# A change to a kernel

A Trainium2 kernel in raw Bass. Each change is traced through the code before it is run; then its result is given, and at the end why.

## The inputs

From the reference program:

~~~python
kernel_name = 'mk_gnn_ffn_d1_gnn_r8_0b0455'
~~~

The reference program's inputs, by name, type and shape:

~~~text
x: float32 [1250, 768]
src: int32 [20000]
dst: int32 [20000]
L0_gnn_W_fc: float32 [64, 64]
L0_gnn_attn_l: float32 [12, 64]
L0_gnn_attn_r: float32 [12, 64]
L0_gnn_W_res: float32 [64, 64]
L0_ffn_gate_w: float32 [32, 768]
L0_ffn_W1: float32 [32, 768, 256]
L0_ffn_b1: float32 [32, 256]
L0_ffn_W2: float32 [32, 256, 256]
L0_ffn_b2: float32 [32, 256]
L0_ffn_W3: float32 [32, 256, 256]
L0_ffn_b3: float32 [32, 256]
L0_ffn_Wl: float32 [32, 256, 768]
L0_ffn_bl: float32 [32, 768]
~~~

## The kernel

This version passes the check below. Parts that the changes do not touch are left out, as marked.

~~~python
from contextlib import ExitStack
import concourse.bass as bass
from concourse import mybir
ALU = mybir.AluOpType
ACT = mybir.ActivationFunctionType
AX = mybir.AxisListType
F32 = mybir.dt.float32
BF16 = mybir.dt.bfloat16
F16 = mybir.dt.float16
I32 = mybir.dt.int32
U32 = mybir.dt.uint32
RMAX = bass.bass_isa.ReduceOp.max
P = 128
SLOPE = 0.2
LN_EPS = 1e-5
GSIZE = 2
WIN = 48
CRING = 8
WSTEP = CRING // GSIZE
WRING = 2
SRING = 4
ACAST = 6
BIAS1 = 6
NEG = 4
WSLOTS = 4
MAX_RANGE = 80.0
MAX_COUNT = 256.0
FAR = 8192.0
class Chain:
    def __init__(self, eng, sem):
        self.eng, self.sem, self.n = eng, sem, 0
    def link(self, ins):
        ins.then_inc(self.sem, 1)
        self.n = self.n + 1
        self.eng.wait_ge(self.sem, self.n)
def at_col(a, i):
    return a[:, i:i + 1] if isinstance(i, int) else a[:, bass.ds(i, 1)]
def at_mid(a, i):
    return a[:, i] if isinstance(i, int) else a[:, bass.ds(i, 1)].squeeze(1)
def run(eng, n, body, chain=None, links=0, first=False):
    n0 = chain.n if chain else 0
    if first:
        body(0, False)
    with eng.Fori(int(first), n - 1) as q:
        if chain:
            chain.n = n0 + q * links
        body(q, False)
    if chain:
        chain.n = n0 + (n - 1) * links
    body(n - 1, True)
def gnn_moe_kernel(nc, x, src, dst, W_fc, attn_l, attn_r, W_res, gate_w,
                   W1, b1, W2, b2, W3, b3, Wl, bl, out, h2_dram, y_dram, res_dram):
    N, F = x.shape
    H, D = attn_l.shape
    E = src.shape[0]
    NX, _, HID = W1.shape
    NT = -(-N // P)
    NP = NT * P
    LAST = N - (NT - 1) * P
    C6 = F // P
    HC = HID // P
    ET = E // P
    EREM = E - ET * P
    ETP = 160
    ET1 = ETP - P
    NG = ETP // GSIZE
    CW = NP + WIN
    KW = NT * WIN
    D1 = D + 1
    ITS = [(0, NT // 2), (NT // 2, NT)]
    PART = NT // 2 * P
    MORE = -(-N // WIN)
    OT = 2 * N // P
    assert NT == 10 and F == 768 and H == 12 and D == 64 and NX == 32 and HID == 256
    with ExitStack() as ctx:
        def sb(name, shape, dt=F32):
            return ctx.enter_context(nc.sbuf_tensor(name, shape, dt))
        def sem(name):
            return ctx.enter_context(nc.semaphore(name))
        banks = [ctx.enter_context(nc.psum_tensor(f"bank{i}", [P, 512], F32)) for i in range(6)]
        duo = ctx.enter_context(nc.psum_tensor("duo", [P, 2, 512], F32))
        ft = sb("ft", [P, NT * H * D1])
        xp_mem = sb("xp_mem", [P, 2 * 1950 + 1300])
# ... lines 84 to 94 left out
        cbf = cbf_mem[:, :].bitcast(BF16).rearrange("p (t n) -> p t n", t=NT)
# ... lines 96 to 102 left out
        mask, nmask = [], []
        off = 0
        for lo, hi in ITS:
# ... lines 106 to 110 left out
        def bias_bank(t, i):
            return banks[(1 + 2 * (t % 3) + i) % 6][:, 0:F // 2]
# ... lines 113 to 123 left out
        YR = 4
        ypair = [agg[:, 2 * F * i:2 * F * (i + 1)] for i in range(YR)]
        xres = [[ft[:, F * (4 + 2 * k + i):F * (5 + 2 * k + i)] for i in range(2)] for k in range(2)]
        def carve(mem, at_float, shape, dt=F32, parts=P):
            n = 1
            for d in shape:
                n *= d
            a = mem[0:parts, at_float:at_float + n]
            if dt != F32:
                a = a.bitcast(dt)
            if len(shape) > 1:
                names = "abcd"[:len(shape)]
                a = a.rearrange(f"p ({' '.join(names)}) -> p {' '.join(names)}",
                                **{c: d for c, d in zip(names[:-1], shape)})
            return a
# ... lines 139 to 184 left out
        before = sb("before", [P, P], BF16)
# ... lines 186 to 201 left out
        a12 = sb("a12", [P, NT, 2 * H])
# ... lines 203 to 221 left out
        a2b = sb("a2b", [P, NP])
# ... lines 223 to 239 left out
        slot_g = sb("slot_g", [P, NX], I32)
        gi = [sb(f"gi{i}", [P, 1], I32) for i in range(WSLOTS)]
        so = [sb(f"so{i}", [P, 1], I32) for i in range(2)]
        (const_ready, pool_chain, dve_chain, edges_zeroed, edges_in, gnnw_zeroed, gnnw_in, small_in,
         edges_float, edges_turned, lo_ready, lo_spread, key_ready, oha_ready, ohb_ready, window_done,
         window_added, counts_ready, bd_turned, bd_ready, bda_done, bda_ready, var1_ready, sd1_ready, var2_ready, sd2_ready, h_ready, h_turned, hT_ready,
         ft_done, ft_ready, res_copied, red_ready, allr_ready, fa_ready, e_made, e_ready, a2_turned, a2T_ready,
         small_turned, smallT_ready, a2m_ready, a2_spread, a2b_ready, compared, mask_ready, x_made, hi_ready,
         rest_made, mid_ready, xp_ready, sums_done, t2_ready, sums_added, x1_ready, h2_ready, h2_turned,
         h2T_ready, logits_done, logits_read, ex_in, ex_lg, ex_made, ex_ready, m_ready, rank_done, gm_ready, gm_turned,
         gmT_ready, sl_ready, slots_done, slots_ready, bias_done, base_ready, xg_zeroed, xg_turned, xgT_a,
         xgT_d, l1_done, g1_ready, l2_done, g2_ready, l3_done, z_ready, l4a_done, l4_done, ya_ready,
         yd_ready, gathers_begun, scatters_begun, neg_ready, ft_free, rden_ready, scaled, maxed, maxed_index, counts_added, counts_zeroed, const2_ready, far_ready, far_all_ready, flag1_ready, more_step, flag2_ready, wide_step, attention_done, rank_max_ready, rank_all_ready, flag3_ready, extra_step, ex_in_w, ex_in_x, ex_out,
         sum_ready, out_done) = [sem(n) for n in (
             "const_ready pool_chain dve_chain edges_zeroed edges_in gnnw_zeroed gnnw_in small_in "
             "edges_float edges_turned lo_ready lo_spread key_ready oha_ready ohb_ready window_done "
             "window_added counts_ready bd_turned bd_ready bda_done bda_ready var1_ready sd1_ready var2_ready sd2_ready h_ready h_turned hT_ready "
             "ft_done ft_ready res_copied red_ready allr_ready fa_ready e_made e_ready a2_turned a2T_ready "
             "small_turned smallT_ready a2m_ready a2_spread a2b_ready compared mask_ready x_made hi_ready "
             "rest_made mid_ready xp_ready sums_done t2_ready sums_added x1_ready h2_ready h2_turned "
             "h2T_ready logits_done logits_read ex_in ex_lg ex_made ex_ready m_ready rank_done gm_ready gm_turned "
             "gmT_ready sl_ready slots_done slots_ready bias_done base_ready xg_zeroed xg_turned xgT_a "
             "xgT_d l1_done g1_ready l2_done g2_ready l3_done z_ready l4a_done l4_done ya_ready "
             "yd_ready gathers_begun scatters_begun neg_ready ft_free rden_ready scaled maxed maxed_index counts_added counts_zeroed const2_ready far_ready far_all_ready flag1_ready more_step flag2_ready wide_step attention_done rank_max_ready rank_all_ready flag3_ready extra_step ex_in_w ex_in_x ex_out "
             "sum_ready out_done").split()]
        x_in = [sem(f"x_in{i}") for i in range(2)]
        res_out = [sem(f"res_out{i}") for i in range(2)]
        xr_in = [sem(f"xr_in{i}") for i in range(2)]
        h2_out = [sem(f"h2_out{i}") for i in range(2)]
        w_in = [sem(f"w_in{i}") for i in range(WSLOTS)]
        xg_in = [sem(f"xg_in{i}") for i in range(WSLOTS)]
        y_out = [sem(f"y_out{i}") for i in range(2)]
        ypair_in = [sem(f"ypair_in{i}") for i in range(YR)]
        MK = 8 + 5 * NG
        WH = 17
        W0, WT = 4, 6 + WH * H
        XS = 58
        X0, XK = XS + 4 * 2 * NT + 5, 20
        block = ctx.enter_context(nc.Block())
        def rows(t):
            return LAST if t == NT - 1 else P
        def chunks(a, c):
            n = a.shape[-1] // P
            return a.rearrange("p (q c) -> p c q", c=n)[:, c, :]
        @block.sync
        def _(sp):
# ... lines 286 to 316 left out
            def load_expert(e, s):
                for tile, w in ((w1s, W1), (w2s, W2), (w3s, W3), (wls, Wl)):
                    w_e = w[e] if isinstance(e, int) else w[bass.ds(e, 1), :, :].squeeze(0)
                    sp.dma_start(tile[s].rearrange("p c m -> p (c m)"),
                                 w_e.rearrange("(p c) m -> p (c m)", p=P)).then_inc(w_in[s], 16)
            sp.wait_ge(smallT_ready, 2)
            load_expert(0, 0)
            for i in range(2):
                sp.wait_ge(res_out[i], 16 * (NT // 2))
            sp.wait_ge(ft_free, 1)
            for t in range(NT + 1):
                if t == 2:
                    sp.wait_ge(attention_done, 1)
                if t >= 2:
                    sp.wait_ge(x1_ready, t - 1)
# ... lines 332 to 371 left out
        def _(pool):
# ... lines 373 to 408 left out
            def parts(h, s):
                pool.wait_ge(xp_ready, h + 1)
                for b in range(2):
                    g.tensor_tensor(x12[:, :, b, :], at_mid(ft4.rearrange("p t h e -> p h t e"), h),
                                    at_mid(e12[:, b].rearrange("p t h -> p h t"), h).unsqueeze(2)
                                    .broadcast_to([P, NT, D1]), ALU.mult).then_inc(x_made, 1)
                pool.wait_ge(hi_ready, h + 1)
                g.tensor_tensor(x12, x12, xp[s][:, :, 0], ALU.subtract).then_inc(rest_made, 1)
                pool.wait_ge(mid_ready, h + 1)
                g.tensor_tensor(xp[s][:, :, 2], x12, xp[s][:, :, 1], ALU.subtract).then_inc(xp_ready, 1)
# ... lines 419 to 428 left out
            pool.sem_inc(ft_free, 1)
            pool.wait_ge(rden_ready, 1)
            with pool.Fori(0, NT) as t:
                g.tensor_tensor(at_mid(base, t).rearrange("p (h e) -> p h e", h=H), at_mid(agg4, t)[:, :, 0:D],
                                at_mid(rden, t).unsqueeze(2).broadcast_to([P, H, D]), ALU.mult)\
                    .then_inc(scaled, 1)
            for i in range(2):
                pool.wait_ge(h2_out[i], 16 * (NT // 2))
# ... lines 437 to 443 left out
            def gather(e, b):
                ch.link(g.tensor_copy(gi[b][:, :], at_col(slot_g, e)))
                pool.sem_inc(gathers_begun, 1)
                g.indirect_dma_start(xg[b], None, h2_dram, bass.IndirectOffsetOnAxis(gi[b][:, 0:1], 0),
                                     bounds_check=token_bound, oob_is_err=False).then_inc(xg_in[b], 16)
            def scatter(e, b):
                ch.link(g.tensor_copy(so[b][:, :], at_col(slot_s, e)))
                pool.wait_ge(ya_ready, e + 1)
                pool.wait_ge(yd_ready, e + 1)
                pool.sem_inc(scatters_begun, 1)
                g.indirect_dma_start(y_dram, bass.IndirectOffsetOnAxis(so[b][:, 0:1], 0), ys[b], None,
                                     bounds_check=row_bound, oob_is_err=False).then_inc(y_out[b], 16)
            for s in range(WSLOTS):
                gather(s, s)
            def group(q, last):
                for s in range(WSLOTS):
                    e = q * WSLOTS + s
                    if not last:
                        pool.wait_ge(xg_turned, e + 1)
                        gather(e + WSLOTS, s)
                    pool.wait_ge(y_out[s % 2], q * 32 + 16 * (s // 2))
                    scatter(e, s % 2)
            pool.wait_ge(rank_max_ready, 1)
            g.partition_all_reduce(rank_all[:, :], rank_max[:, :], P, RMAX).then_inc(rank_all_ready, 1)
            run(pool, NX // WSLOTS, group, ch, 2 * WSLOTS, first=True)
            pool.wait_ge(flag3_ready, 1)
            with pool.If(pool.value_load(flags[0:1, 2:3]) > 0):
                g.iota(iota_o, pattern=[[1, OT]], base=0, channel_multiplier=0,
                       allow_small_or_imprecise_dtypes=True).then_inc(extra_step, 1)
                pool.wait_ge(y_out[0], NX // 2 * 16)
                with pool.Fori(0, OT) as j:
                    pool.wait_ge(extra_step, j * XK + (X0 + 1))
                    g.tensor_copy(gi[0][:, :], at_col(ov_g, j)).then_inc(extra_step, 1)
                    pool.wait_ge(extra_step, j * XK + (X0 + 2))
                    g.tensor_copy(so[0][:, :], at_col(ov_s, j)).then_inc(extra_step, 1)
                    pool.wait_ge(extra_step, j * XK + (X0 + 3))
                    pool.sem_inc(gathers_begun, 1)
                    g.indirect_dma_start(xg[0], None, h2_dram, bass.IndirectOffsetOnAxis(gi[0][:, 0:1], 0),
                                         bounds_check=token_bound, oob_is_err=False).then_inc(ex_in_x, 16)
                    pool.wait_ge(extra_step, j * XK + (X0 + XK - 1))
                    pool.sem_inc(scatters_begun, 1)
                    g.indirect_dma_start(y_dram, bass.IndirectOffsetOnAxis(so[0][:, 0:1], 0), ys[0], None,
                                         bounds_check=row_bound, oob_is_err=False).then_inc(ex_out, 16)
                    pool.wait_ge(ex_out, j * 16 + 16)
                    pool.sem_inc(extra_step, 2)
        @block.vector
        def _(dve):
            v = nc.vector
            ch = Chain(dve, dve_chain)
            link = ch.link
            dve.sem_inc(window_added, WRING)
            dve.sem_inc(compared, 2 * NT)
            dve.sem_inc(sums_added, SRING)
            dve.wait_ge(edges_in, 16 * 6)
            v.tensor_copy(edges_f[:, 0:2, :], edges[:, 0:2, :]).then_inc(edges_float, 1)
            v.tensor_copy(edges_f[0:ET1, 2:4, :], edges[0:ET1, 2:4, :]).then_inc(edges_float, 1)
            dve.wait_ge(edges_float, 2)
            v.tensor_reduce(tmin[:, 0:1], edges_f[:, 1, :], AX.X, ALU.min).then_inc(edges_float, 1)
            v.tensor_reduce(tmin[0:ET1, 1:2], edges_f[0:ET1, 3, :], AX.X, ALU.min).then_inc(edges_float, 1)
            dve.wait_ge(edges_turned, 1)
            link(v.tensor_copy(lo_row[0:1, :], banks[1][0:1, 0:ETP]))
            link(v.tensor_reduce(lo_min[0:1, :], lo_row[0:1, :].rearrange("p (g k) -> p g k", k=GSIZE),
                                 AX.X, ALU.min))
            v.tensor_copy(lo_int[0:1, :], lo_min[0:1, :]).then_inc(lo_ready, 1)
# ... lines 508 to 518 left out
            link(v.scalar_tensor_tensor(key[:, :], jt_f[:, :], float(WIN), dd[:, :], ALU.mult, ALU.add))
            v.tensor_reduce(far[:, :], pen[:, :], AX.X, ALU.max).then_inc(far_ready, 1)
            v.tensor_tensor(key[:, :], key[:, :], pen[:, :], ALU.add).then_inc(key_ready, 1)
            dve.wait_ge(bd_turned, 1)
# ... lines 523 to 528 left out
            dve.wait_ge(const_ready, 1)
            def one_hot_rows(q, part):
                n = CRING // 2
                r0 = part * n
                dve.wait_ge(window_done, q * WSTEP + (part + 1) * (WSTEP // 2))
                v.tensor_tensor(oha[:, r0:r0 + n, :], iota_p[:, :].unsqueeze(1).broadcast_to([P, n, P]),
                                (jp_h[:, q * CRING + r0:q * CRING + r0 + n] if isinstance(q, int) else
                                 jp_h[:, bass.ds(q * CRING + r0, n)]).unsqueeze(2).broadcast_to([P, n, P]),
                                ALU.is_equal).then_inc(oha_ready, n)
            def one_hot_columns(q, part, i):
                r = part * CRING // 2 + i
                v.tensor_scalar(ohb[:, r, :], iota_k[:, :], at_col(key, q * CRING + r), None,
                                ALU.is_equal).then_inc(ohb_ready, 1)
            def add_window(q, part, i):
                w = part * WSTEP // 2 + i
                gq = q * WSTEP + w
                lo = dve.value_load(at_col(lo_int[0:1, :], gq), min_val=0, max_val=N - 1)
                dve.wait_ge(window_done, gq + (WSTEP + 1))
                dve.wait_ge(window_added, gq + WRING)
                v.tensor_tensor(c32[:, :, bass.ds(lo, WIN)], c32[:, :, bass.ds(lo, WIN)],
                                banks[w % WRING][:, 0:KW].rearrange("p (t n) -> p t n", t=NT), ALU.add)\
                    .then_inc(window_added, 1)
# ... lines 551 to 564 left out
            def norm(t, xin, hout, var_ready, sd_ready, done, meanwhile=None):
                for i in range(2):
                    link(v.bn_stats(bns[:, i, :], xin[:, i * F // 2:(i + 1) * F // 2]))
                dve.wait_ge(done, t)
                link(v.bn_aggr(mv[:, :], bns[:, :, :]))
                v.tensor_scalar(ve[:, :], mv[:, 1:2], LN_EPS, None, ALU.add).then_inc(var_ready, 1)
                if meanwhile:
                    meanwhile()
                dve.wait_ge(sd_ready, t + 1)
                link(v.reciprocal(rstd[:, :], sd[:, :]))
                v.tensor_scalar(hout, xin, mv[:, 0:1], rstd[:, 0:1], ALU.subtract, ALU.mult).then_inc(done, 1)
            def norm1(t, s, q):
                dve.wait_ge(x_in[s], q * 16 + 16)
                dve.wait_ge(h_turned, t + 1)
                norm(t, xt[s], ht[s], var1_ready, sd1_ready, h_ready)
            def copy_sums(t):
                s = t % 2
                if t >= 2:
                    dve.wait_ge(res_out[s], t // 2 * 16)
                dve.wait_ge(ft_done, t * 2 + 2)
                v.tensor_copy(rt[s][:, 0:512], banks[4][:, :]).then_inc(res_copied, 1)
                v.tensor_copy(rt[s][:, 512:F], banks[5][:, 0:F - 512]).then_inc(res_copied, 1)
                v.tensor_copy(a12[:, t], banks[5][:, 256:256 + 2 * H]).then_inc(res_copied, 1)
# ... lines 588 to 592 left out
            QT = ETP // CRING // NT
# ... lines 594 to 607 left out
            dve.wait_ge(window_added, NG + WRING)
            dve.wait_ge(far_all_ready, 1)
            v.tensor_copy(flags[0:1, 0:1], far_all[0:1, :]).then_inc(flag1_ready, 1)
            dve.wait_ge(flag1_ready, 1)
            with dve.If(dve.value_load(flags[0:1, 0:1]) > 0):
                with dve.Fori(0, MORE) as p_:
                    n = p_ * MK
                    for i, make in enumerate((
# ... lines 616 to 623 left out
                            lambda: v.tensor_tensor(key[:, :], key[:, :], pen, ALU.add))):
                        dve.wait_ge(more_step, n + (i + 1))
                        make().then_inc(more_step, 1)
                    with dve.Fori(0, NG) as gq:
                        m = n + gq * 5
                        dve.wait_ge(more_step, m + 9)
                        v.tensor_tensor(oha[:, 0:GSIZE, :], iota_p[:, :].unsqueeze(1).broadcast_to([P, GSIZE, P]),
                                        jp_h[:, bass.ds(gq * GSIZE, GSIZE)].unsqueeze(2)
                                        .broadcast_to([P, GSIZE, P]), ALU.is_equal).then_inc(more_step, 1)
                        for r in range(GSIZE):
                            v.tensor_scalar(ohb[:, r, :], iota_k[:, :], at_col(key, gq * GSIZE + r), None,
                                            ALU.is_equal).then_inc(more_step, 1)
                        lo = dve.value_load(at_col(lo_int[0:1, :], gq), min_val=0, max_val=N)
                        dve.wait_ge(more_step, m + 13)
                        v.tensor_tensor(c32[:, :, bass.ds(lo, WIN)], c32[:, :, bass.ds(lo, WIN)],
                                        banks[0][:, 0:KW].rearrange("p (t n) -> p t n", t=NT), ALU.add)\
                            .then_inc(more_step, 1)
                dve.wait_ge(more_step, 1 + MORE * MK)
            dve.sem_inc(counts_added, 1)
            dve.wait_ge(res_copied, 3 * NT)
            v.tensor_reduce(red[:, 0:1], a12[:, :, 0:H], AX.XY, ALU.max).then_inc(red_ready, 1)
            link(v.tensor_scalar(na1[:, :, :], a12[:, :, 0:H], -1.0, None, ALU.mult))
            v.tensor_reduce(red[:, 1:2], na1[:, :, :], AX.XY, ALU.max).then_inc(red_ready, 1)
            v.tensor_reduce(degree[:, ACAST:NT], c32[:, ACAST:NT, 0:NP], AX.X, ALU.add)\
                .then_inc(counts_ready, NT - ACAST)
# ... lines 649 to 652 left out
            link(v.tensor_scalar(fa[:, 0], sA[:, :, :], 1.0 - SLOPE, 0.0, ALU.mult, ALU.min))
            v.tensor_scalar(fa[:, 1], sA[:, :, :], SLOPE - 1.0, 0.0, ALU.mult, ALU.min).then_inc(fa_ready, 1)
            v.tensor_copy(cbf[:, ACAST:NT, :], c32[:, ACAST:NT, 0:NP]).then_inc(counts_ready, 1)
            dve.wait_ge(small_turned, 1)
            v.tensor_copy(gateT[:, :, :], banks[3][:, 0:C6 * NX].rearrange("p (c n) -> p c n", c=C6))\
# ... lines 658 to 660 left out
            dve.wait_ge(counts_ready, NT + 1)
            v.tensor_reduce(red[:, 2:3], degree[:, :], AX.X, ALU.max).then_inc(red_ready, 1)
            dve.wait_ge(allr_ready, 2)
            link(v.tensor_tensor(flag_f[:, 0:1], allr[0:1, 0:1], allr[0:1, 1:2], ALU.add))
            link(v.tensor_scalar(flag_f[:, 1:2], flag_f[:, 0:1], MAX_RANGE, None, ALU.is_gt))
            link(v.tensor_scalar(flag_f[:, 2:3], allr[0:1, 2:3], MAX_COUNT, None, ALU.is_gt))
            link(v.tensor_tensor(flag_f[:, 3:4], flag_f[:, 1:2], flag_f[:, 2:3], ALU.max))
            v.tensor_copy(flags[0:1, 1:2], flag_f[:, 3:4]).then_inc(flag2_ready, 1)
            dve.wait_ge(flag2_ready, 1)
            dve.wait_ge(e_ready, 1)
            for i in range(2):
                dve.wait_ge(res_out[i], 16 * (NT // 2))
            def masks(h, i, add):
                lo, hi = ITS[i]
                dve.wait_ge(a2b_ready, h * 4 + (2 if i == 0 else 4))
                dve.wait_ge(sums_done, h * NT + (ITS[0][1] if i == 0 else NT))
                for jt in range(NT):
                    v.scalar_tensor_tensor(mask[i][:, jt, :], a2b[:, lo * P:hi * P], at_col(na1[:, jt, :], h),
                                           cbf[:, jt, lo * P:hi * P], ALU.is_ge, ALU.mult).then_inc(compared, 1)
                    if jt in (4, 7, 9):
                        add((4, 7, 9).index(jt))
                dve.wait_ge(compared, h * (2 * NT) + (2 * NT + (i + 1) * NT))
                v.tensor_tensor(nmask[i][:, NEG:NT], mask[i][:, NEG:NT], cbf[:, NEG:NT, lo * P:hi * P],
                                ALU.subtract).then_inc(mask_ready, 1)
                add(3)
                add(4)
            def add_sum(h, s, t):
                r = (s * NT + t) % SRING
                dve.wait_ge(t2_ready, h * NT + (t + 1))
                v.scalar_tensor_tensor(at_mid(agg4[:, t], h), banks[r][:, 0:D1], at_col(f12[:, 0, t, :], h),
                                       t2[:, r, :], ALU.mult, ALU.subtract).then_inc(sums_added, 1)
            def heads(hh, last):
                for s in range(2):
                    h = hh * 2 + s
                    masks(h, 1, lambda t: add_sum(h, s, t))
                    if last and s == 1:
                        for t in range(NT // 2, NT):
                            add_sum(h, s, t)
                    else:
                        masks(h + 1, 0, lambda t: add_sum(h, s, NT // 2 + t))
            wide = dve.value_load(flags[0:1, 1:2])
            with dve.If(wide < 1):
                for i, (lo, hi) in enumerate(ITS):
                    v.tensor_scalar(nmask[i][:, 0:NEG], cbf[:, 0:NEG, lo * P:hi * P], -1.0, None, ALU.mult)\
                        .then_inc(neg_ready, 1)
                masks(0, 0, lambda jt: None)
                run(dve, H // 2, heads)
                dve.wait_ge(sums_added, SRING + H * NT)
            with dve.Else():
                with dve.Fori(0, NT) as t:
# ... lines 711 to 719 left out
                    with dve.Fori(0, H) as h:
# ... lines 721 to 732 left out
                        dve.wait_ge(wide_step, c + 7)
                        v.tensor_reduce(m_row[:, :], p_row, AX.X, ALU.max).then_inc(wide_step, 1)
                        dve.wait_ge(wide_step, c + 8)
                        v.tensor_scalar(e_row, e_row, m_row[:, 0:1], 0.0, ALU.subtract, ALU.min)\
# ... lines 737 to 750 left out
            link(v.tensor_scalar(rden[:, :, :], agg4[:, :, :, D], 1e-37, None, ALU.max))
            v.reciprocal(rden[:, :, :], rden[:, :, :]).then_inc(rden_ready, 1)
            def x1_norm(t, s, q):
                bt = at_mid(base, t)
                dve.wait_ge(xr_in[s], q * 32 + 32)
                dve.wait_ge(scaled, t + 1)
                link(v.tensor_tensor(bt, bt, xres[1][s], ALU.add))
                v.scalar_tensor_tensor(bt, bt, 0.0, xres[0][s], ALU.max, ALU.add).then_inc(x1_ready, 1)
                dve.wait_ge(x1_ready, t + 1)
                dve.wait_ge(h2_turned, t + 1)
                dve.wait_ge(h2_out[s], q * 16)
                norm(t, bt, xg[s], var2_ready, sd2_ready, h2_ready,
                     (lambda: largest(t - 2)) if t >= 2 else None)
            def largest(t):
                dve.wait_ge(logits_read, t + 1)
                v.max(mx8[:, t, :], lg[:, t, :]).then_inc(maxed, 1)
                dve.wait_ge(maxed, t + 1)
                v.max_index(ix8[:, t, :], mx8[:, t, :], lg[:, t, :]).then_inc(maxed_index, 1)
# ... lines 769 to 823 left out
            def add_biases(ts):
                for t in ts:
                    dve.wait_ge(bias_done, t + 1)
                    for i in range(2):
                        v.tensor_tensor(base[:, t, i * F // 2:(i + 1) * F // 2],
                                        base[:, t, i * F // 2:(i + 1) * F // 2], bias_bank(t, i), ALU.add)\
                            .then_inc(base_ready, 1)
            add_biases(range(BIAS1))
            def turn(e, b):
                dve.wait_ge(xg_turned, e + 1)
                v.tensor_copy(xgT[b][:, 3:6, :], duo[:, 1, 0:3 * P].rearrange("p (c n) -> p c n", c=3))\
                    .then_inc(xgT_d, 1)
# ... lines 836 to 850 left out
            with dve.If(dve.value_load(flags[0:1, 2:3]) > 0):
                step = [1]
                def then(ins):
                    ins.then_inc(extra_step, 1)
                    step[0] += 1
                    dve.wait_ge(extra_step, step[0])
# ... lines 857 to 904 left out
                with dve.Fori(0, OT) as j:
# ... lines 906 to 917 left out
                    for i in range(2):
                        v.tensor_scalar(ys[0][:, i * F // 2:(i + 1) * F // 2], banks[4 + i][:, 0:F // 2],
                                        at_col(ov_v[:, 1, :], j), None, ALU.mult).then_inc(extra_step, 1)
                dve.wait_ge(extra_step, X0 + OT * XK + 1)
            add_biases(range(BIAS1, NT))
            dve.wait_ge(base_ready, 2 * NT)
            for t in range(NT):
                dve.wait_ge(ypair_in[t % YR], 16 * (t // YR + 1))
                for k in range(2):
                    ins = v.tensor_tensor(base[0:rows(t), t, :], base[0:rows(t), t, :],
                                          ypair[t % YR][0:rows(t), F * k:F * (k + 1)], ALU.add)
                    if k == 0:
                        link(ins)
                    else:
                        ins.then_inc(sum_ready, 1)
        @block.scalar
        def _(act):
            a = nc.scalar
            def deviation(t, var_ready, sd_ready):
                act.wait_ge(var_ready, t + 1)
                a.activation(sd[:, :], ve[:, :], ACT.Sqrt).then_inc(sd_ready, 1)
            deviation(0, var1_ready, sd1_ready)
            def tiles1(q, last):
                for s in range(2):
                    t = q * 2 + s
                    act.wait_ge(h_turned, t + 3)
                    for i in range(2):
                        a.activation(hTt[s][:, 3 * i:3 * i + 3, :],
                                     duo[:, i, 0:3 * P].rearrange("p (c n) -> p c n", c=3), ACT.Copy)\
                            .then_inc(hT_ready, 1)
                    if not (last and s == 1):
# ... lines 949 to 955 left out
            run(act, NT // 2, tiles1)
            act.wait_ge(counts_added, 1)
            for jt in range(ACAST):
                a.activation(cbf[:, jt, :], c32[:, jt, 0:NP], ACT.Copy, accum_out=degree[:, jt:jt + 1])\
                    .then_inc(counts_ready, 1)
            act.wait_ge(fa_ready, 1)
            for b in range(2):
                a.activation(e12[:, b], a12[:, :, 0:H], ACT.Exp, bias=nA[:, b:b + 1],
                             scale=1.0 if b == 0 else SLOPE).then_inc(e_made, 1)
            a.activation(f12[:, :, :, :].rearrange("p b t h -> p (b t h)"),
                         fa[:, :, :, :].rearrange("p b t h -> p (b t h)"), ACT.Exp).then_inc(e_made, 1)
            act.wait_ge(a2_turned, 1)
            for i in range(3):
                n = min(512, NP - 512 * i)
                a.activation(a2T[:, 512 * i:512 * i + n], banks[i][0:H, 0:n], ACT.Copy).then_inc(a2T_ready, 1)
            act.wait_ge(e_made, 3)
            act.sem_inc(e_ready, 1)
            act.wait_ge(a2T_ready, 3)
            def pick(h):
                act.wait_ge(a2_spread, h)
                a.activation(a2m[:, :], a2T[:, :], ACT.Copy, scale=at_col(ident[0:H, :], h)).then_inc(a2m_ready, 1)
            def spread0(h):
                act.wait_ge(a2_spread, h + 1)
                act.wait_ge(compared, h * (2 * NT) + NT)
                a.activation(a2b[:, 0:512], banks[4][:, :], ACT.Copy).then_inc(a2b_ready, 1)
                a.activation(a2b[:, 512:PART], duo[:, 0, 0:PART - 512], ACT.Copy).then_inc(a2b_ready, 1)
            def spread1(h):
                act.wait_ge(compared, h * (2 * NT) + 2 * NT)
                a.activation(a2b[:, PART:1024], duo[:, 0, PART - 512:512], ACT.Copy).then_inc(a2b_ready, 1)
                a.activation(a2b[:, 1024:NP], duo[:, 1, 0:NP - 1024], ACT.Copy).then_inc(a2b_ready, 1)
            def high(h, s):
                act.wait_ge(x_made, h * 2 + 2)
                act.wait_ge(sums_done, h * NT)
                a.activation(xp[s][:, :, 0], x12, ACT.Copy).then_inc(hi_ready, 1)
            def middle(h, s):
                act.wait_ge(rest_made, h + 1)
                a.activation(xp[s][:, :, 1], x12, ACT.Copy).then_inc(mid_ready, 1)
            def second_sums(h, s, ts):
                for t in ts:
                    r = (s * NT + t) % SRING
                    act.wait_ge(sums_done, h * NT + (t + 1 + NT))
                    a.activation(t2[:, r, :], banks[r][:, D1:2 * D1], ACT.Copy,
                                 scale=at_col(f12[:, 1, t, :], h)).then_inc(t2_ready, 1)
            def heads(hh, last):
                for s in range(2):
                    h = hh * 2 + s
                    more = not (last and s == 1)
                    if more:
                        spread0(h + 1)
                        high(h + 1, 1 - s)
                    second_sums(h, s, range(0, NT // 2))
                    if more:
                        middle(h + 1, 1 - s)
                        spread1(h + 1)
                        if not (last and s == 0):
                            pick(h + 2)
                    second_sums(h, s, range(NT // 2, NT))
            pick(0)
            high(0, 0)
            spread0(0)
            middle(0, 0)
            spread1(0)
            act.wait_ge(flag2_ready, 1)
            with act.If(act.value_load(flags[0:1, 1:2]) < 1):
                pick(1)
                run(act, H // 2, heads)
            with act.Else():
                act.wait_ge(wide_step, 2)
                for i in range(3):
                    n = min(512, NP - 512 * i)
                    a.activation(a2T[:, 512 * i:512 * i + n], banks[i][0:H, 0:n], ACT.Copy).then_inc(wide_step, 1)
                with act.Fori(0, NT) as t:
                    with act.Fori(0, H) as h:
                        c = t * WT + h * WH + (W0 + 7)
                        act.wait_ge(wide_step, c)
                        a.activation(a2m[:, :], a2T[:, :], ACT.Copy, scale=at_col(ident[0:H, :], h))\
                            .then_inc(wide_step, 1)
# ... lines 1033 to 1035 left out
            def tiles2(q, last):
                for s in range(2):
                    t = q * 2 + s
                    if not (last and s == 1):
                        deviation(t + 1, var2_ready, sd2_ready)
                    act.wait_ge(h2_turned, t + 3)
                    for i in range(2):
                        a.activation(xgT[s][:, 3 * i:3 * i + 3, :],
                                     duo[:, i, 0:3 * P].rearrange("p (c n) -> p c n", c=3), ACT.Copy)\
                            .then_inc(h2T_ready, 1)
                    act.wait_ge(logits_done, t + 1)
                    a.activation(at_mid(lg, t), banks[4 + s][:, 0:NX], ACT.Copy).then_inc(logits_read, 1)
# ... lines 1048 to 1058 left out
            def turn(e, b):
                act.wait_ge(xg_turned, e + 1)
                a.activation(xgT[b][:, 0:3, :], duo[:, 0, 0:3 * P].rearrange("p (c n) -> p c n", c=3), ACT.Copy)\
                    .then_inc(xgT_a, 1)
            def gelu1(e, b):
                for m in range(HC):
                    act.wait_ge(l1_done, e * 2 + (m + 1))
                    a.activation(hid[0][b][:, m, :], banks[m][:, 0:P], ACT.Gelu,
                                 bias=at_col(bT[:, 0, m, :], e)).then_inc(g1_ready, 1)
            def group(q, last):
                for s in range(WSLOTS):
# ... lines 1070 to 1073 left out
                    for m in range(HC):
                        act.wait_ge(l2_done, e * 2 + (m + 1))
                        a.activation(hid[1][b][:, m, :], banks[2 + m][:, 0:P], ACT.Gelu,
                                     bias=at_col(bT[:, 1, m, :], e)).then_inc(g2_ready, 1)
                    if more:
                        gelu1(e + 1, 1 - b)
                    act.wait_ge(l4a_done, e + 1)
                    act.wait_ge(y_out[b], q * 32 + 16 * (s // 2))
                    a.activation(ys[b][:, 0:F // 2], banks[4][:, 0:F // 2], ACT.Copy,
                                 scale=at_col(slot_v[:, 1, :], e)).then_inc(ya_ready, 1)
            turn(0, 0)
            gelu1(0, 0)
            run(act, NX // WSLOTS, group, first=True)
            act.wait_ge(flag3_ready, 1)
            with act.If(act.value_load(flags[0:1, 2:3]) > 0):
                with act.Fori(0, OT) as j:
# ... lines 1090 to 1098 left out
        def _(pe):
            T = nc.tensor
# ... lines 1101 to 1121 left out
            def windows(q, part):
                for w in range(part * WSTEP // 2, (part + 1) * WSTEP // 2):
                    pe.wait_ge(window_added, q * WSTEP + (w + 1))
                    for k in range(GSIZE):
                        r = w * GSIZE + k
                        pe.wait_ge(oha_ready, q * CRING + (r + 1))
                        pe.wait_ge(ohb_ready, q * CRING + (r + 1))
                        ins = T.matmul(banks[w % WRING][:, 0:KW], oha[:, r, :], ohb[:, r, :],
                                       start=(k == 0), stop=(k == GSIZE - 1))
                    ins.then_inc(window_done, 1)
            pe.wait_ge(bda_ready, 1)
            def transposes(tile, done):
                for c in range(C6):
                    ins = T.transpose(duo[:, c // 3, P * (c % 3):P * (c % 3) + P],
                                      tile(c), ident[:, :])
                ins.then_inc(done, 1)
# ... lines 1138 to 1187 left out
            def spread(h):
                pe.wait_ge(a2m_ready, h + 1)
                pe.wait_ge(a2b_ready, h * 4)
                T.matmul(banks[4][:, :], ones_f[0:H, :], a2m[:, 0:512], start=True, stop=True)
                T.matmul(duo[:, 0, :], ones_f[0:H, :], a2m[:, 512:1024], start=True, stop=True)
                T.matmul(duo[:, 1, 0:NP - 1024], ones_f[0:H, :], a2m[:, 1024:NP], start=True, stop=True)\
                    .then_inc(a2_spread, 1)
            def heads(hh, last):
                for s in range(2):
                    h = hh * 2 + s
                    if not (last and s == 1):
                        spread(h + 1)
                    pe.wait_ge(xp_ready, h + 2)
                    for i, (lo, hi) in enumerate(ITS):
                        pe.wait_ge(mask_ready, h * 2 + (i + 1))
                        for t in range(lo, hi):
                            r = (s * NT + t) % SRING
                            pe.wait_ge(sums_added, h * NT + (t + 1))
                            cols = slice((t - lo) * P, (t - lo + 1) * P)
                            for jt in range(NT):
                                both = 2 if jt < NEG else 1
                                for k in range(3):
                                    T.matmul(banks[r][:, 0:both * D1], mask[i][:, jt, cols],
                                             xp[s][:, jt, k, 0:both].rearrange("p b e -> p (b e)"),
                                             start=(jt == 0 and k == 0), stop=False)
                            for jt in range(NT):
                                for k in range(3):
                                    ins = T.matmul(banks[r][:, D1:2 * D1], nmask[i][:, jt, cols],
                                                   xp[s][:, jt, k, 1, :], start=False,
                                                   stop=(jt == NT - 1 and k == 2))
                            ins.then_inc(sums_done, 1)
# ... lines 1219 to 1255 left out
            def tiles2(q, last):
                for s in range(2):
                    t = q * 2 + s
                    pe.wait_ge(h2_ready, t + 1)
                    pe.wait_ge(h2T_ready, t * 2)
                    transposes(lambda c: chunks(xg[s], c), h2_turned)
                    pe.wait_ge(h2T_ready, t * 2 + 2)
                    pe.wait_ge(logits_read, q * 2)
                    for c in range(C6):
                        ins = T.matmul(banks[4 + s][:, 0:NX], xgT[s][:, c, :], gateT[:, c, :],
                                       start=(c == 0), stop=(c == C6 - 1))
                    ins.then_inc(logits_done, 1)
# ... lines 1268 to 1287 left out
            def biases(ts):
                for t in ts:
                    if t >= 3:
                        pe.wait_ge(base_ready, 2 * (t - 2))
                    for i in range(2):
                        ins = T.matmul(bias_bank(t, i), gmT[:, t * P:(t + 1) * P],
                                       bln[:, i * F // 2:(i + 1) * F // 2], start=True, stop=True)
                    ins.then_inc(bias_done, 1)
            biases(range(BIAS1))
            pe.wait_ge(base_ready, 2 * BIAS1)
            def turn(e, q, s):
                pe.wait_ge(xg_in[s], q * 16 + 16)
                pe.wait_ge(xgT_a, e)
                pe.wait_ge(xgT_d, e)
                transposes(lambda c: chunks(xg[s], c), xg_turned)
            def layer1(e, s, b, m, q):
                if m == 0:
                    pe.wait_ge(w_in[s], q * 64 + 64)
                    pe.wait_ge(xgT_a, e + 1)
                    pe.wait_ge(xgT_d, e + 1)
                pe.wait_ge(g1_ready, e * 2 + (m - 1) if not isinstance(e, int) or e > 0 else 0)
                for c in range(C6):
                    ins = T.matmul(banks[m][:, 0:P], chunks(w1s[s][:, c, :], m), xgT[b][:, c, :],
                                   start=(c == 0), stop=(c == C6 - 1))
                ins.then_inc(l1_done, 1)
            def layer(w, xin, done):
                for m in range(HC):
                    for c in range(HC):
                        ins = T.matmul(banks[2 + m][:, 0:P], chunks(w[:, c, :], m), xin[:, c, :],
                                       start=(c == 0), stop=(c == HC - 1))
                    ins.then_inc(done, 1)
# ... lines 1319 to 1384 left out
_INS = ['x', 'src', 'dst', 'L0_gnn_W_fc', 'L0_gnn_attn_l', 'L0_gnn_attn_r', 'L0_gnn_W_res', 'L0_ffn_gate_w',
        'L0_ffn_W1', 'L0_ffn_b1', 'L0_ffn_W2', 'L0_ffn_b2', 'L0_ffn_W3', 'L0_ffn_b3', 'L0_ffn_Wl', 'L0_ffn_bl']
_DEBUG = False
def kernel(**inputs):
# ... lines 1389 to 1394 left out
    for name in _INS:
        a = _np.ascontiguousarray(inputs[name])
        arrays[f"in_{name}"] = a
        args.append(nc.dram_tensor(f"in_{name}", a.shape, _mybir.dt.from_np(a.dtype), kind="ExternalInput").ap())
    n, f = inputs['x'].shape
    padded = -(-n // 128) * 128
    out = nc.dram_tensor("out", (n, f), _mybir.dt.float32, kind="ExternalOutput").ap()
    kind = "ExternalOutput" if _DEBUG else "Internal"
    h2 = nc.dram_tensor("h2", (padded, f), _mybir.dt.float32, kind=kind).ap()
    y = nc.dram_tensor("y", (2 * padded, f), _mybir.dt.float32, kind=kind).ap()
    res = nc.dram_tensor("res", (padded, f), _mybir.dt.float32, kind=kind).ap()
# ... lines 1406 to 1409 left out
~~~

## The check

Each version is built for the chip and then run in the instruction-level simulator with its race detector on. The run must end, and the outputs must be finite and agree with the reference within bounds. A version can fail by a data race, a semaphore race, a deadlock, NaN or inf, wrong values, a read of memory that it has not written, or a refusal by the build. The simulator fills memory that was never written with NaN and refuses most reads of bytes that still belong to an earlier tile.

## Change 1, to the kernel above

~~~diff
--- before.py
+++ after.py
@@ -21,7 +21,9 @@
 SRING = 4
 ACAST = 6
 BIAS1 = 6
-NEG = 4
+SIGN0 = 4
+SIGNM = 7
+NEG = 2
 WSLOTS = 4
 MAX_RANGE = 80.0
 MAX_COUNT = 256.0
@@ -68,6 +70,7 @@
     KW = NT * WIN
     D1 = D + 1
     ITS = [(0, NT // 2), (NT // 2, NT)]
+    NS = NT - SIGN0
     PART = NT // 2 * P
     MORE = -(-N // WIN)
     OT = 2 * N // P
@@ -249,7 +252,7 @@
          h2T_ready, logits_done, logits_read, ex_in, ex_lg, ex_made, ex_ready, m_ready, rank_done, gm_ready, gm_turned,
          gmT_ready, sl_ready, slots_done, slots_ready, bias_done, base_ready, xg_zeroed, xg_turned, xgT_a,
          xgT_d, l1_done, g1_ready, l2_done, g2_ready, l3_done, z_ready, l4a_done, l4_done, ya_ready,
-         yd_ready, gathers_begun, scatters_begun, neg_ready, ft_free, rden_ready, scaled, maxed, maxed_index, counts_added, counts_zeroed, const2_ready, far_ready, far_all_ready, flag1_ready, more_step, flag2_ready, wide_step, attention_done, rank_max_ready, rank_all_ready, flag3_ready, extra_step, ex_in_w, ex_in_x, ex_out,
+         yd_ready, gathers_begun, scatters_begun, neg_ready, signs_begun, signed, multiplied, cut, ft_free, rden_ready, scaled, maxed, maxed_index, counts_added, counts_zeroed, const2_ready, far_ready, far_all_ready, flag1_ready, more_step, flag2_ready, wide_step, attention_done, rank_max_ready, rank_all_ready, flag3_ready, extra_step, ex_in_w, ex_in_x, ex_out,
          sum_ready, out_done) = [sem(n) for n in (
              "const_ready pool_chain dve_chain edges_zeroed edges_in gnnw_zeroed gnnw_in small_in "
              "edges_float edges_turned lo_ready lo_spread key_ready oha_ready ohb_ready window_done "
@@ -260,7 +263,7 @@
              "h2T_ready logits_done logits_read ex_in ex_lg ex_made ex_ready m_ready rank_done gm_ready gm_turned "
              "gmT_ready sl_ready slots_done slots_ready bias_done base_ready xg_zeroed xg_turned xgT_a "
              "xgT_d l1_done g1_ready l2_done g2_ready l3_done z_ready l4a_done l4_done ya_ready "
-             "yd_ready gathers_begun scatters_begun neg_ready ft_free rden_ready scaled maxed maxed_index counts_added counts_zeroed const2_ready far_ready far_all_ready flag1_ready more_step flag2_ready wide_step attention_done rank_max_ready rank_all_ready flag3_ready extra_step ex_in_w ex_in_x ex_out "
+             "yd_ready gathers_begun scatters_begun neg_ready signs_begun signed multiplied cut ft_free rden_ready scaled maxed maxed_index counts_added counts_zeroed const2_ready far_ready far_all_ready flag1_ready more_step flag2_ready wide_step attention_done rank_max_ready rank_all_ready flag3_ready extra_step ex_in_w ex_in_x ex_out "
              "sum_ready out_done").split()]
         x_in = [sem(f"x_in{i}") for i in range(2)]
         res_out = [sem(f"res_out{i}") for i in range(2)]
@@ -492,7 +495,7 @@
             ch = Chain(dve, dve_chain)
             link = ch.link
             dve.sem_inc(window_added, WRING)
-            dve.sem_inc(compared, 2 * NT)
+            dve.sem_inc(compared, 2 * SIGN0)
             dve.sem_inc(sums_added, SRING)
             dve.wait_ge(edges_in, 16 * 6)
             v.tensor_copy(edges_f[:, 0:2, :], edges[:, 0:2, :]).then_inc(edges_float, 1)
@@ -674,12 +677,21 @@
                 lo, hi = ITS[i]
                 dve.wait_ge(a2b_ready, h * 4 + (2 if i == 0 else 4))
                 dve.wait_ge(sums_done, h * NT + (ITS[0][1] if i == 0 else NT))
-                for jt in range(NT):
+                for jt in range(SIGN0):
                     v.scalar_tensor_tensor(mask[i][:, jt, :], a2b[:, lo * P:hi * P], at_col(na1[:, jt, :], h),
                                            cbf[:, jt, lo * P:hi * P], ALU.is_ge, ALU.mult).then_inc(compared, 1)
-                    if jt in (4, 7, 9):
-                        add((4, 7, 9).index(jt))
-                dve.wait_ge(compared, h * (2 * NT) + (2 * NT + (i + 1) * NT))
+                    if jt == 2:
+                        add(0)
+                n = (h * 2 + i) * 2
+                for b, (j0, j1) in enumerate(((SIGN0, SIGNM), (SIGNM, NT))):
+                    dve.wait_ge(signed, h * (2 * NS) + (2 * NS + i * NS + j1 - SIGN0))
+                    v.tensor_tensor(mask[i][:, j0:j1], mask[i][:, j0:j1], cbf[:, j0:j1, lo * P:hi * P],
+                                    ALU.mult).then_inc(multiplied, 1)
+                    add(1 + b)
+                    dve.wait_ge(multiplied, n + (b + 1))
+                    v.tensor_scalar(mask[i][:, j0:j1], mask[i][:, j0:j1], 0.0, None, ALU.max).then_inc(cut, 1)
+                dve.wait_ge(compared, h * (2 * SIGN0) + (2 * SIGN0 + (i + 1) * SIGN0))
+                dve.wait_ge(cut, n + 2)
                 v.tensor_tensor(nmask[i][:, NEG:NT], mask[i][:, NEG:NT], cbf[:, NEG:NT, lo * P:hi * P],
                                 ALU.subtract).then_inc(mask_ready, 1)
                 add(3)
@@ -933,6 +945,7 @@
         @block.scalar
         def _(act):
             a = nc.scalar
+            act.sem_inc(signed, 2 * NS)
             def deviation(t, var_ready, sd_ready):
                 act.wait_ge(var_ready, t + 1)
                 a.activation(sd[:, :], ve[:, :], ACT.Sqrt).then_inc(sd_ready, 1)
@@ -976,11 +989,13 @@
                 a.activation(a2m[:, :], a2T[:, :], ACT.Copy, scale=at_col(ident[0:H, :], h)).then_inc(a2m_ready, 1)
             def spread0(h):
                 act.wait_ge(a2_spread, h + 1)
-                act.wait_ge(compared, h * (2 * NT) + NT)
+                act.wait_ge(compared, h * (2 * SIGN0) + SIGN0)
+                act.wait_ge(signed, h * (2 * NS) + NS)
                 a.activation(a2b[:, 0:512], banks[4][:, :], ACT.Copy).then_inc(a2b_ready, 1)
                 a.activation(a2b[:, 512:PART], duo[:, 0, 0:PART - 512], ACT.Copy).then_inc(a2b_ready, 1)
             def spread1(h):
-                act.wait_ge(compared, h * (2 * NT) + 2 * NT)
+                act.wait_ge(compared, h * (2 * SIGN0) + 2 * SIGN0)
+                act.wait_ge(signed, h * (2 * NS) + 2 * NS)
                 a.activation(a2b[:, PART:1024], duo[:, 0, PART - 512:512], ACT.Copy).then_inc(a2b_ready, 1)
                 a.activation(a2b[:, 1024:NP], duo[:, 1, 0:NP - 1024], ACT.Copy).then_inc(a2b_ready, 1)
             def high(h, s):
@@ -996,20 +1011,39 @@
                     act.wait_ge(sums_done, h * NT + (t + 1 + NT))
                     a.activation(t2[:, r, :], banks[r][:, D1:2 * D1], ACT.Copy,
                                  scale=at_col(f12[:, 1, t, :], h)).then_inc(t2_ready, 1)
+            def signs(h, i, jts):
+                lo, hi = ITS[i]
+                for jt in jts:
+                    a.activation(mask[i][:, jt, :], a2b[:, lo * P:hi * P], ACT.Sign,
+                                 bias=at_col(a12[:, jt, 0:H], h)).then_inc(signed, 1)
+            def part(h, s, i, sign_h, sign_i, work):
+                t = i * (NT // 2)
+                if sign_h is not None:
+                    act.wait_ge(a2b_ready, sign_h * 4 + (2 if sign_i == 0 else 4))
+                    act.wait_ge(sums_done, sign_h * NT + (ITS[0][1] if sign_i == 0 else NT))
+                    act.sem_inc(signs_begun, 1)
+                    signs(sign_h, sign_i, range(SIGN0, SIGNM))
+                second_sums(h, s, (t,))
+                if sign_h is not None:
+                    signs(sign_h, sign_i, range(SIGNM, NT))
+                second_sums(h, s, (t + 1, t + 2))
+                for k, do in enumerate(work):
+                    do()
+                    if k < 2:
+                        second_sums(h, s, (t + 3 + k,))
+                second_sums(h, s, range(t + 3 + min(2, len(work)), t + 5))
             def heads(hh, last):
                 for s in range(2):
                     h = hh * 2 + s
                     more = not (last and s == 1)
+                    part(h, s, 0, h, 1, [lambda: spread0(h + 1), lambda: high(h + 1, 1 - s)] if more else [])
                     if more:
-                        spread0(h + 1)
-                        high(h + 1, 1 - s)
-                    second_sums(h, s, range(0, NT // 2))
-                    if more:
-                        middle(h + 1, 1 - s)
-                        spread1(h + 1)
+                        work = [lambda: spread1(h + 1), lambda: middle(h + 1, 1 - s)]
                         if not (last and s == 0):
-                            pick(h + 2)
-                    second_sums(h, s, range(NT // 2, NT))
+                            work.append(lambda: pick(h + 2))
+                        part(h, s, 1, h + 1, 0, work)
+                    else:
+                        part(h, s, 1, None, None, [])
             pick(0)
             high(0, 0)
             spread0(0)
@@ -1017,6 +1051,8 @@
             spread1(0)
             act.wait_ge(flag2_ready, 1)
             with act.If(act.value_load(flags[0:1, 1:2]) < 1):
+                act.wait_ge(neg_ready, 2)
+                signs(0, 0, range(SIGN0, NT))
                 pick(1)
                 run(act, H // 2, heads)
             with act.Else():
~~~

### Trace

1. Hunks in order.
   - Constants: `SIGN0 = 4`, `SIGNM = 7`, `NEG` 4→2, and `NS` = 6.
   - Four semaphores: `signs_begun`, `signed`, `multiplied`, `cut`.
   - The `compared` preload becomes 8.
   - `masks` compares only jt 0..3, then multiplies and clips jt 4..6 and 7..9.
   - `act.sem_inc(signed, 2 * NS)` preloads 12.
   - `spread0`/`spread1` wait on the new `compared` counts and on `signed`.
   - `signs` and `part` are new, and ScalarE's `heads` is reordered.
   - `signs(0, 0, range(SIGN0, NT))` runs before `pick(1)`, behind `neg_ready`.

2. Do the signs give the same mask? The old mask is `(a2b >= na1) * cbf` with `na1 = -a12`. The new one is `max(sign(a2b + a1) * cbf, 0)`. They differ only at a sum of exactly 0, where both exponential branches have the same value, so the split between mask and nmask does not alter the result. `Sign` is among the ScalarE functions the Trainium skill lists. The bias is a [P, 1] column of `a12`, and the output is SBUF. Legal, and numerically equivalent.

3. Does `NEG = 2` leave a gap? The fill writes `nmask[i][:, 0:NEG]`, jt 0..1, and masks writes `NEG:NT`, jt 2..9. PE uses `both = 2 if jt < NEG`, so jt 0..1 add mask·x2 and their nmask is -cbf, which sums to (mask-cbf)·x2. For jt ≥ 2 nmask is mask-cbf. The first matmul, `jt == 0 and k == 0`, still covers both column blocks. The shape of `nmask` is in lines left out, but indices 2..3 lie inside the range 0..9 used for jt.

4. Counts of `compared`. Preload 8; masks(0,0) takes it to 12, masks(0,1) to 16. The wait for (0,0) is 0+8+4 = 12 and for (0,1) is 16. For h = 5, i = 0 it is 40+12 = 52, equal to 8+40+4. For h = 11, i = 1 it is 88+16 = 104, equal to 8+24·4. `spread0(h)` waits 8h+4, which is masks(h-1,0) done; `spread1(h)` waits 8h+8. All agree.

5. Counts of `signed`. Preload 12, six per (h, i). The DVE waits for (0,0) are 15 and 18; for (0,1) 21 and 24; for (11,1) 12·11+12+6+6 = 156 = 12+24·6. `spread0(h)` waits 12h+6, the end of signs(h-1,0), and `spread1(h)` waits 12h+12. For h = 0 both are met by the preload. `multiplied` and `cut` grow by two per masks call: n is 0, 2, ..., 46, with waits n+1 and n+2 for the multiply and n+2 for `cut`. Each counter has one engine incrementing it.

6. Are DVE's in-place steps ordered? The multiply waits for `signed`, the clip for `multiplied` n+b+1, and the nmask read for `compared` and `cut` n+2. PE reads after `mask_ready`, which follows the nmask instruction and hence all of these. Closed by `dve.wait_ge(cut, n + 2)`.

7. Can ScalarE overwrite a mask in use? In `part` it waits `sums_done` sign_h·10+5 or +10, the same thresholds as masks. `second_sums` puts head h's tile t at h·10+t+11, so the count has an offset of 10, and 10h+5 means head h-1 finished t = 0..4, the users of mask[0]. DVE's earlier nmask read precedes `mask_ready`, which PE awaited. Compare writes go to jt 0..3 and signs to jt 4..9, disjoint. The first write of mask[0] comes after `neg_ready` 2, by which DVE has passed its `res_out` waits.

8. Deadlock? Take head 0. ScalarE's part 0 needs `a2b_ready` 4 and `sums_done` 10, both available early. It issues signs(0,1) jt 4..6, waits for sum 0, then issues jt 7..9. DVE's masks(0,1) does `add(0)` after jt 2, needing t2 of tile 0, which ScalarE gives without DVE's later work. `add(1)` and `add(2)` need tiles 1 and 2, which precede `spread0(1)`. `spread0(1)` needs `compared` 12 and `signed` 18, both already past, and `a2_spread` 2 from PE at the start of head 0. Part 1 needs `sums_done` 15; tile 4 needs only `add_sum` 0. Then tile 5 needs `mask_ready` 2, after `add(2)`; tile 9 needs `add_sum` 5, at jt 2 of masks(1,0). A middle head repeats this shifted; head 11 passes None for the second signs and has no spread. No cycle.

9. What orders the reads of `a2b` by `Sign`? In `part`: `act.wait_ge(a2b_ready, sign_h * 4 + (2 if sign_i == 0 else 4))`. For sign_h = 0, i = 1 that is 4, both halves complete. For (1,0) it is 6, `spread0(1)` complete. These reads close on completion counts.

10. The prologue call does not go through `part`. Its order on ScalarE is `spread0(0)`, which writes `a2b[:, 0:512]` and `a2b[:, 512:PART]`; then `middle(0, 0)`, `spread1(0)`, `act.wait_ge(flag2_ready, 1)`, the branch, `act.wait_ge(neg_ready, 2)`, and `signs(0, 0, range(SIGN0, NT))`, reading `a2b[:, 0:640]`. Is `a2b_ready` 2 awaited anywhere before the read? ScalarE does not name it there.

11. Could another wait carry it? `neg_ready` comes from the DVE fills of `nmask`; DVE first waits for `a2b_ready` in masks(0,0), after those fills. `flag2_ready` and `res_out` depend on degrees and residual stores. `e_ready` was raised before `spread0(0)`. `rest_made` 1 in middle depends on `hi_ready` 1, from `high(0, 0)` ahead of the spread. `spread1(0)` waits for `compared` 8 and `signed` 12, the preloads. None follows completion of the two a2b writes.

12. Does one queue suffice? ScalarE is strict FIFO, but the Trainium skill (VectorE: DVE Perf Modes) reports same-engine read-after-write without a semaphore as stale, ScalarE's accumulator-to-scale case included. It also reports that one intervening DVE op removed it on the chip, and here three activations and a branch intervene; so stale values are unlikely in practice. That is a measurement, not a completion wait. The kernel itself takes such waits on ScalarE: `act.wait_ge(a2T_ready, 3)` stands before `pick` reads ScalarE's own `a2T`. The read at step 10 is thus ordered only by issue.

13. Remaining risk: `signs_begun` is only incremented, so it can falsify no wait. `act.sem_inc(signed, 2 * NS)` precedes every ScalarE increment.

14. Weighing: counts, banks and values hold. The fault is the first `Sign` reading `a2b[:, 0:640]` after ScalarE's own writes with no wait on `a2b_ready`, present on every schedule of the narrow path. The forecast is that the race detector reports it first; the remaining doubt is whether it counts spaced in-order activations as ordered.

Verdict before the run: it fails with a data race (chance of passing: 32 in 100).

### Result

The version failed with a data race.

~~~text
RaceCondition: Single-core race (core 0)
READ(a2b) without proper synchronization with prior op WRITE(a2b) which is Activation instruction #65, but this READ is only synchronized with Activation instructions through #64.
Prior Instruction I-4646 : ACT Activation wait:S[signed]>=6 out=[dt.float32@a2b_set:[[1280, 128], [1, 512]]] in=[dt.float32@bank4_set:[[512, 128], [1, 512]], 0, 1, 0] func=ActivationFunctionType.Copy  update:S[a2b_ready]++1
Current Instruction I-4660 : ACT Activation wait:S[neg_ready]>=2 out=[dt.bfloat16@c_mem_set+2560:[[26560, 128], [1, 640]]] in=[dt.float32@a2b_set:[[1280, 128], [1, 640]], dt.float32@a12_set+96:[[240, 128], [1, 1]], 1, 0] func=ActivationFunctionType.Sign  update:S[signed]++1
~~~

## Trying a fix

Steps 10 to 12 found it. I-4646 is the first copy of `spread0(0)`, ScalarE's activation #65; I-4660 is the prologue `Sign`, ordered only through #64. A wait for `a2b_ready` 2 covers both copies, as `part` already does for later heads.

~~~diff
--- before.py
+++ after.py
@@ -1052,4 +1052,5 @@
             act.wait_ge(flag2_ready, 1)
             with act.If(act.value_load(flags[0:1, 1:2]) < 1):
+                act.wait_ge(a2b_ready, 2)
                 act.wait_ge(neg_ready, 2)
                 signs(0, 0, range(SIGN0, NT))
~~~

Count 2 means both `spread0(0)` writes have landed, which are the 640 columns that the prologue signs read. The increments come from earlier ScalarE work whose waits do not depend on these signs, so no deadlock arises. No count changes. The later signs have waits in `part`. The remaining risk is a second fault in the reordered heads or in left-out memory overlays that the early stop hid. Chance of passing: 84 in 100.

The patched version passed the check.

The run passed, so the added wait for `a2b_ready` 2 orders the prologue `Sign` after both copies of `spread0(0)`. The patched version was not run on a chip. The patch cures the fault and keeps every line of the change; it gives up only issuing that `Sign` before the second copy completes.

## Why change 1 failed

The deciding rule is the message's: a later ScalarE instruction needs an explicit drain or a wait on the completion of the ScalarE write that it reads, or on something ordered after that completion, and issue order does not stand in for it. Before the change, `a2b` was read by DVE in `masks`, behind `dve.wait_ge(a2b_ready, ...)`.

Whether a chip is harmed is unclear. The Trainium skill (VectorE: DVE Perf Modes) measured stale same-engine reads without a semaphore, one ScalarE case among them, but also that one intervening DVE op removed them. Three activations stand between the second write of `spread0(0)` and the `Sign`; this was not run on a chip.

The trace in hindsight. The forecast was right. Steps 10 and 11 decided it, and step 12 had the right rule. The recount agrees: `compared` 12, 16, 52, 104; `signed` 15, 18, 21, 24, 156; `multiplied` up to 48 from n = 46.

The result settles the doubt left in step 14: the detector does not count spaced in-order activations as ordered. The patched version, which differs by the one wait, also supports steps 2 to 8 on values, counts and deadlock in the simulator. Step 3 rested partly on the unseen shape of `nmask`, step 7 on the unseen preload of `sums_done`.

To carry over. When work moves to the engine that itself writes the operand, check every call, the prologue one included, for a wait on that write's completion semaphore or on something ordered after it; the old consumer's wait on another engine does not come along.
